# A change to a kernel

A Trainium2 kernel in raw Bass. Each change is traced through the code before it is run; then its result is given, and at the end why.

## The inputs

From the reference program:

~~~python
kernel_name = 'mk_macaron_d1_jaxref_r8_b2c473'
_drawn_inputs = setup_inputs
def setup_inputs(seed: int=0):
    np.random.seed(seed)
    _w = jnp.asarray
    def _L0_attn_setup():
        import jax, jax.numpy as jnp
        import numpy as np
        HIDDEN = 512
        HEAD_DIM = 128
        N_Q_HEADS = 32
        N_KV_HEADS = 8
        SLIDING_WINDOW = 128
        ROPE_THETA = 10000.0
        BATCH, SEQ = (1, 256)
        def _rope(t, pos):
            d = t.shape[-1]
            half = d // 2
            inv_freq = ROPE_THETA ** (-jnp.arange(half, dtype=jnp.float32) / half)
            ang = pos[:, None].astype(jnp.float32) * inv_freq[None, :]
            cos = jnp.cos(ang)[None, :, None, :]
            sin = jnp.sin(ang)[None, :, None, :]
            t1, t2 = (t[..., :half], t[..., half:])
            return jnp.concatenate([t1 * cos - t2 * sin, t1 * sin + t2 * cos], axis=-1)
        key = jax.random.key(seed)
        ks = jax.random.split(key, 5)
        w_scale = HIDDEN ** (-0.5)
        return {'x': jax.random.normal(ks[0], (BATCH, SEQ, HIDDEN), jnp.float32), 'wq': jax.random.normal(ks[1], (HIDDEN, N_Q_HEADS * HEAD_DIM), jnp.float32) * w_scale, 'wk': jax.random.normal(ks[2], (HIDDEN, N_KV_HEADS * HEAD_DIM), jnp.float32) * w_scale, 'wv': jax.random.normal(ks[3], (HIDDEN, N_KV_HEADS * HEAD_DIM), jnp.float32) * w_scale, 'wo': jax.random.normal(ks[4], (N_Q_HEADS * HEAD_DIM, HIDDEN), jnp.float32) * w_scale}
    _L0_attn_in = _L0_attn_setup()
    def _L0_ffn_setup():
        import jax, jax.numpy as jnp
        import numpy as np
        B, S, D, O, E, R = (2, 512, 512, 512, 8, 16)
        TOP_K = 2
        SCALING = 32.0 / 16.0
        key = jax.random.key(seed)
        k = jax.random.split(key, 6)
        x = jax.random.normal(k[0], (B, S, D), dtype=jnp.float32)
        W_base = jax.random.normal(k[1], (O, D), dtype=jnp.float32) * 0.02
        b_base = jax.random.normal(k[2], (O,), dtype=jnp.float32) * 0.02
        W_router = jax.random.normal(k[3], (E, D), dtype=jnp.float32) * 0.01
        lora_A = jax.random.normal(k[4], (E, R, D), dtype=jnp.float32) * (1.0 / np.sqrt(D))
        lora_B = jax.random.normal(k[5], (E, O, R), dtype=jnp.float32) * 0.02
        return {'x': x, 'W_base': W_base, 'b_base': b_base, 'W_router': W_router, 'lora_A': lora_A, 'lora_B': lora_B}
    _L0_ffn_in = _L0_ffn_setup()
    _d = {'L0_attn_x': _L0_attn_in['x'], 'L0_attn_wq': _L0_attn_in['wq'], 'L0_attn_wk': _L0_attn_in['wk'], 'L0_attn_wv': _L0_attn_in['wv'], 'L0_attn_wo': _L0_attn_in['wo'], 'L0_ffn_W_base': _L0_ffn_in['W_base'], 'L0_ffn_b_base': _L0_ffn_in['b_base'], 'L0_ffn_W_router': _L0_ffn_in['W_router'], 'L0_ffn_lora_A': _L0_ffn_in['lora_A'], 'L0_ffn_lora_B': _L0_ffn_in['lora_B']}
    _x0 = _d['L0_attn_x']
    _d['L0_attn_x'] = jax.random.normal(jax.random.fold_in(jax.random.key(seed), 1), (4, 256, 512), dtype=_x0.dtype)
    del _x0
    return _d
def setup_inputs(seed=0):
    import zlib
    import numpy as np
    out = dict(_drawn_inputs(seed))
    spreads = {}
    factors = {}
    for name, (base, spread) in spreads.items():
        noise = np.random.default_rng([zlib.crc32(name.encode()), seed]).standard_normal(out[name].shape)
        drawn = base * np.exp(spread * noise) if base else spread * noise
        out[name] = jnp.asarray(drawn.astype(out[name].dtype))
    for name, factor in factors.items():
        out[name] = (out[name] * factor).astype(out[name].dtype)
    return out
~~~

## The kernel

This version passes the check below. Parts that the changes do not touch are left out, as marked.

~~~python
from contextlib import ExitStack
import numpy as np
import concourse.bass as bass
import concourse.mybir as mybir
from concourse.alu_op_type import AluOpType as ALU
F32 = mybir.dt.float32
F32R = mybir.dt.float32r
I32 = mybir.dt.int32
ACT = mybir.ActivationFunctionType
P = 128
BATCH, SEQ, HID = 4, 256, 512
TOK = BATCH * SEQ
NT = TOK // P
KT = HID // P
HEADS, KV, DH = 32, 8, 128
G = HEADS // KV
WINDOW = 128
EXPERTS, RANK, OUT = 8, 16, 512
# ... lines 19 to 36 left out
    before = sum(LAST_HALVES[0]) if last and hf else 0
# ... lines 38 to 49 left out
assert WINDOW == P and SEQ == 2 * P and OUT == HID and G * DH == HID
# ... lines 51 to 65 left out
def macaron(nc, x_in, wq, wk, wv, wo, w_base, b_base, w_router, lora_a, lora_b, ident_in, mask_in, side_in, rope_in, out):
    ctx = ExitStack()
    with ctx:
        def sb(name, shape, dt=F32):
            return ctx.enter_context(nc.sbuf_tensor(name, shape, dt))
        def sem(name):
            return ctx.enter_context(nc.semaphore(name))
        x = sb("x", [P, NT, HID])
        xnT = [sb(f"xnT_{s}", [P, KT, TOK], F32R) for s in ("hi", "lo")]
# ... lines 75 to 82 stand in the diff
        raw = sb("raw", [P, RING, HID])
        wq_s = [sb(f"wq_{s}", [P, KT, G * DH], F32R) for s in ("hi", "lo")]
        wk_s = [sb(f"wk_{s}", [P, KT, DH], F32R) for s in ("hi", "lo")]
        wv_s = [sb(f"wv_{s}", [P, KT, DH], F32R) for s in ("hi", "lo")]
        wo_s = [sb(f"wo_{s}", [P, G, HID], F32R) for s in ("hi", "lo")]
        q = [sb(f"q_{s}", [P, 2, G, HALF], F32R) for s in ("hi", "lo")]
# ... lines 89 to 95 left out
        pT_both = sb("pT_hi_lo", [P, 2, 3, G, P], F32R)
        pT = [pT_both[:, s, :, :, :] for s in range(2)]
        oT = [sb(f"oT_{s}", [P, 2, 2, G, P], F32R) for s in ("hi", "lo")]
# ... lines 99 to 113 left out
        ebuf = sb("ebuf", [P, 2, 2, 16])
        etop = sb("etop", [P, 2, 8])
        two = sb("two", [P, 2, 8])
        rest = sb("rest", [P, 2, 16])
        esum = sb("esum", [P, 2])
        einv = sb("einv", [P, 2])
# ... lines 120 to 125 stand in the diff
        A, S, T, O, C = bank[0:2], bank[2:4], bank[4], bank[5:7], bank[7]
        OUTB = [[[bank[4], bank[5]], [bank[6], bank[7]]], [[bank[0], bank[1]], [bank[6], bank[7]]]]
# ... lines 128 to 134 stand in the diff
            if ln == 1 and t >= 6 or ln == 2 and t >= 2:
                return bank[4 + t % 2]
            return A[t % 2]
        def xn_buf(ln, t):
            if ln == 1:
                return (prob, sm)[t % 2][:, :, P:3 * P]
            return swap[:, t % 2, :].rearrange("p (a n) -> p a n", a=2)
        ident_landed, tables_landed = sem("ident_landed"), sem("tables_landed")
        x_landed = [sem(f"x_landed{i}") for i in range(NT // 2)]
        w_landed = [sem(f"ffn_w_landed{i}") for i in range(4)]
        la_landed, lbr_landed, b_landed = sem("lora_a_landed"), sem("lora_b_landed"), sem("bias_landed")
        preset, warm_ready = sem("preset"), sem("warm_up_ready")
        prep_tr, prep_hi, prep_lo = sem("prep_transposed"), sem("prep_hi"), sem("prep_lo")
        kept, refetched = sem("wb_kept"), sem("wb_refetched")
# ... lines 149 to 155 stand in the diff
        out_done, x_out = sem("ffn_out_done"), sem("ffn_x_done")
        stored = sem("stored")
        raw_landed = [sem(f"raw_landed{i}") for i in range(RING)]
        conv_hi, conv_lo = sem("w_hi_done"), sem("w_lo_done")
        a_done, a_free = sem("proj_done"), sem("proj_bank_read")
        vcopy_done, vdiff_done, vt_done = sem("vT_copied"), sem("vT_diff"), sem("v_transposed")
        swap_done, t2_done, sum_done = sem("swap_done"), sem("sin_done"), sem("rope_sum_done")
        qhi_done, qlo_done, vhi_done = sem("qk_hi"), sem("qk_lo"), sem("v_hi")
        part_done = sem("part_scores_done")
        s_done, min_done, exp_done = sem("scores_done"), sem("min_done"), sem("exp_done")
        rinv_done, norm_done = sem("rinv_done"), sem("norm_done")
        parted, mask_turn = sem("pT_parted"), sem("mask_turn")
        t_done, pthi_done, ptlo_done = sem("pT_done"), sem("pT_hi"), sem("pT_lo")
        pv_done, othi_done, otlo_done = sem("pv_done"), sem("oT_hi"), sem("oT_lo")
        c_done, x_added = sem("wo_done"), sem("attn_x_done")
        def wait(eng, s, n):
            if not isinstance(n, int) or n > 0:
                eng.wait_ge(s, n)
# ... lines 174 to 191 left out
        def rstd_steps(engine, then, t0, t1):
            vr, y, a, b = var[:, t0:t1], rstd[:, t0:t1], nt1[:, t0:t1], nt2[:, t0:t1]
            then(engine.tensor_scalar(vr, mv[:, t0:t1, 1], EPS, None, ALU.add))
            then(engine.tensor_scalar(y.bitcast(I32), vr.bitcast(I32), -0.5, RSQRT_MAGIC, ALU.mult, ALU.add))
            for _ in range(NEWTON):
                then(engine.tensor_tensor(a, y, y, ALU.mult))
                if engine is nc.vector:
                    then(engine.scalar_tensor_tensor(b, a, -0.5, vr, ALU.mult, ALU.mult))
                    then(engine.scalar_tensor_tensor(y, b, 1.5, y, ALU.add, ALU.mult))
                else:
                    then(engine.tensor_tensor(b, a, vr, ALU.mult))
                    then(engine.tensor_scalar(b, b, -0.5, 1.5, ALU.mult, ALU.add))
# ... lines 204 to 206 left out
        def _(sp):
# ... lines 208 to 214 left out
            lbv = rot[:, 0, :].rearrange("p (c e r) -> p c e r", c=OUT // P, e=EXPERTS)
            for c in range(OUT // P):
# ... lines 217 to 226 left out
            def group(g, last):
# ... lines 228 to 230 left out
                for kind, i in order:
# ... lines 232 to 234 left out
                    elif kind == "o":
                        sp.wait_ge(conv_lo, wq_lo(g, i))
                        off, src = i, wo[bass.ds(g * (G * DH) + i * DH, DH), :]
                    elif kind == "q":
# ... lines 239 to 244 left out
            sp.wait_ge(prep_tr, 6)
# ... lines 246 to 254 left out
            with sp.Fori(1, KV - 1) as g:
                group(g, False)
            group(KV - 1, True)
            sp.wait_ge(kept, 32)
            sp.wait_ge(s_done, SLOTS * (2 * KV - 1))
# ... lines 260 to 262 left out
            for t in range(NT):
                sp.wait_ge(x_out, NT + t + 1)
# ... lines 265 to 267 left out
        def _(pool):
            nc.gpsimd.memset(bias_rows[0:33, :].bitcast(F32), 0.0).then_inc(preset, 1)
            nc.gpsimd.memset(one_rows[0:33, :].bitcast(F32), 0.0).then_inc(preset, 1)
            pool.wait_ge(preset, 2)
            for r in (0, 32):
                nc.gpsimd.memset(one_rows[r:r + 1, :].bitcast(F32), 1.0).then_inc(preset, 1)
            pool.wait_ge(preset, 4)
# ... lines 275 to 280 stand in the diff
                                        ALU.subtract).then_inc(bias_lo, 1)
                pool.wait_ge(bias_lo, 1)
            steps = [0]
            def then(ins):
                steps[0] += 1
                ins.then_inc(pool_step, 1)
                pool.wait_ge(pool_step, steps[0])
            def norm_rstd(ln, t0, t1):
                pool.wait_ge(aggr, NT * ln + t1)
                then(nc.gpsimd.tensor_scalar(shift[:, t0:t1], mv[:, t0:t1, 0], -1.0, None, ALU.mult))
                rstd_steps(nc.gpsimd, then, t0, t1)
                nc.gpsimd.tensor_tensor(shift[:, t0:t1], shift[:, t0:t1], rstd[:, t0:t1], ALU.mult).then_inc(rstd_done, 1)
# ... lines 293 to 304 left out
            def p_part(u, s):
# ... lines 306 to 308 left out
                nc.gpsimd.affine_select(pT_both[:, :, 2, h, :], pT_both[:, :, 1, h, :].bitcast(F32),
                                        pattern=[[0, 2], [1, P]], compare_op=ALU.is_ge, fill=zero,
                                        base=0, channel_multiplier=-1).then_inc(parted, 1)
            def rope_lo(j, m, par):
                r = 5 * j + m
                hi = k[0][:, par, :] if m == 0 else q[0][:, par, m - 1, :]
                lo = k[1][:, par, :] if m == 0 else q[1][:, par, m - 1, :]
                pool.wait_ge(qhi_done, r + 1)
                nc.gpsimd.tensor_tensor(lo, rot[:, m % 2, :], hi.bitcast(F32), ALU.subtract).then_inc(qlo_done, 1)
            def weights(g, hf, s, last):
                if hf == 0 and s == 4:
                    for i in range(G):
                        split_lo(wo_pos(g, i), (6 + i) % RING, wo_s[0][:, i, :], wo_s[1][:, i, :])
# ... lines 322 to 327 left out
                    split_lo(wv_pos(g + 1), (6 + 9) % RING, wv_s[0][:, :, :], wv_s[1][:, :, :])
            def group(g, first, last):
                for hf in range(2):
                    for s in range(SLOTS):
                        split, m = (ended(first, last, hf, c) for c in (s - 1, s))
                        if m is not None and m < 5:
# ... lines 334 to 339 stand in the diff
                            rope_lo(target(g, last, hf), split, 1 if last else 1 - hf)
                        weights(g, hf, s, last)
            norm_rstd(0, 2, 4)
            split_bias()
            norm_rstd(0, 4, NT)
            split_lo(0, 0, wk_s[0][:, :, :], wk_s[1][:, :, :])
            norm_rstd(1, 0, 2)
            for i in range(KT - 1):
                split_lo(1 + i, (1 + i) % RING, wq_s[0][:, i, :], wq_s[1][:, i, :])
            norm_rstd(1, 2, 4)
            split_lo(KT, KT % RING, wq_s[0][:, KT - 1, :], wq_s[1][:, KT - 1, :])
            norm_rstd(1, 4, 6)
# ... lines 352 to 354 left out
                    rope_sin(0, m)
                if m:
                    rope_lo(0, m - 1, 0)
            group(0, True, False)
            with pool.Fori(1, KV - 1) as g:
# ... lines 360 to 365 stand in the diff
            for c in range(OUT // P):
                act.dma_start(raw[:, c, :], wbv[:, c, :]).then_inc(w_landed[c], 16)
            for r in range(2):
                act.dma_start(b_stage[r], b_base.rearrange("(a n) -> a n", a=1)).then_inc(b_landed, 16)
            def prepare_router():
                act.wait_ge(prep_tr, 1)
                nc.scalar.activation(ar[0][:, :, 0:ER], bank[2][:, :].rearrange("p (t n) -> p t n", t=KT),
                                     ACT.Copy).then_inc(prep_hi, 1)
                act.wait_ge(prep_tr, 2)
                nc.scalar.activation(ar[0][:, :, ER:ARW], bank[3][:, 0:KT * EXPERTS].rearrange("p (t n) -> p t n", t=KT),
                                     ACT.Copy).then_inc(prep_hi, 1)
            def prepare_dense(lo, hi):
                for d in range(lo, hi):
                    act.wait_ge(prep_tr, 3 + d)
                    nc.scalar.activation(wb[0][:, d, :], bank[4 + d][:, :], ACT.Copy).then_inc(prep_hi, 1)
            def prepare_lora_b():
                act.wait_ge(prep_tr, 7)
                nc.scalar.activation(lb[0][:, :], bank[6][:, :], ACT.Copy).then_inc(prep_hi, 1)
                act.wait_ge(b_landed, 32)
# ... lines 385 to 390 stand in the diff
                nc.scalar.activation(xnT[0][:, :, t * P:(t + 1) * P],
                                     xt_bank(ln, t)[:, :].rearrange("p (c n) -> p c n", c=KT), ACT.Copy).then_inc(xhi_done, 1)
            def xn(ln, t):
                i = NT * ln + t
                wait(act, tr_done, i - 1)
                nc.scalar.activation(xn_buf(ln, t), x[:, t, :].rearrange("p (a n) -> p a n", a=2), ACT.Identity,
                                     bias=shift[:, t:t + 1], scale=rstd[:, t:t + 1]).then_inc(xn_done, 1)
            def ht_hi(f, pr):
                p = 4 * f + pr
                act.wait_ge(ht_done, p + 1)
                wait(act, out_done, NT * f + 2 * (pr - 1))
                nc.scalar.activation(oT[0][:, pr % 2, 0, 0:2, :], ht_bank(f, pr)[:, 0:2 * P].rearrange("p (i n) -> p i n", i=2),
                                     ACT.Copy).then_inc(hthi_done, 1)
            def router_copy(f, pr):
                p = 4 * f + pr
                act.wait_ge(ar_done, p + 1)
                for i in range(2):
                    last = nc.scalar.activation(ar_part[:, i, :], S[i][:, ARW:2 * ARW], ACT.Copy)
# ... lines 409 to 415 left out
            def split_hi(n, slot, count, dst):
# ... lines 417 to 420 left out
                nc.scalar.activation(dst, src, ACT.Copy).then_inc(conv_hi, 1)
            def weights(g, hf, s, last, part):
                def count(off):
                    return 2 * g + (6 + off) // RING + 1
                if hf == 0 and s == 4:
                    for i in part:
                        wait(act, c_done, 8 * g)
                        split_hi(wo_pos(g, i), (6 + i) % RING, count(i), wo_s[0][:, i, :])
# ... lines 429 to 438 left out
            def rope_swap(j, m):
                r = 5 * j + m
                act.wait_ge(a_done, 6 * j + m + 1)
                wait(act, sum_done, {0: r, 1: r - 2}.get(m, r - 1))
                half = DH // 2
                for a, b in ((0, half), (half, 0)):
                    last = nc.scalar.activation(swap[a:a + half, m % 2, :], A[m % 2][b:b + half, :], ACT.Copy)
                    last.then_inc(swap_done, 1) if a else None
            def rope_hi(j, m, par):
                r = 5 * j + m
                hi = k[0][:, par, :] if m == 0 else q[0][:, par, m - 1, :]
                act.wait_ge(sum_done, r + 1)
                wait(act, s_done, SLOTS * (j - 1))
                nc.scalar.activation(hi, rot[:, m % 2, :], ACT.Copy).then_inc(qhi_done, 1)
            def v_copy(j):
                act.wait_ge(a_done, 6 * j + 6)
                act.wait_ge(sum_done, 5 * j + 4)
                nc.scalar.activation(v_half(swap[:, 1, :], 0), v_half(A[1][:, :], 0), ACT.Copy).then_inc(vcopy_done, 1)
            def v_hi(j, par):
                act.wait_ge(vt_done, j + 1)
                wait(act, pv_done, 4 * (j - 1))
                nc.scalar.activation(v[0][:, par, :, :], A[1][:, :].rearrange("p (t n) -> p t n", t=HT),
                                     ACT.Copy).then_inc(vhi_done, 1)
            def softmax_exp(u, s):
                act.wait_ge(min_done, u + 1)
                for i, (lo, hi) in enumerate(((0, P), (P, 2 * P))):
                    src = S[s % 2][:, 2 * P:3 * P] if i else sm[:, s % 2, 0:P]
                    last = nc.scalar.activation(S[s % 2][:, lo:hi], src, ACT.Exp,
                                                bias=nmax[:, s % 2, i:i + 1], scale=-1.0,
                                                accum_out=rsum[:, s % 2, i:i + 1])
                last.then_inc(exp_done, 1)
            def p_hi(u, s, beta):
                act.wait_ge(t_done, u + 1)
                wait(act, pv_done, 2 * beta)
                nc.scalar.activation(pT[0][:, 0:2, s % G, :], T[:, 0:2 * P].rearrange("p (c n) -> p c n", c=2),
                                     ACT.Copy).then_inc(pthi_done, 1)
            def o_hi(beta, par):
                for i in range(2):
                    act.wait_ge(pv_done, 2 * beta + i + 1)
                    wait(act, c_done, 2 * (beta - 1))
                    nc.scalar.activation(oT[0][:, par, i, :, :], O[i][:, :].rearrange("p (h n) -> p h n", h=G),
                                         ACT.Copy).then_inc(othi_done, 1)
            def group(g, first, last):
                for hf in range(2):
                    for s in range(SLOTS):
                        u, beta, b = 16 * g + 8 * hf + s, 4 * g + 2 * hf + s // G, s // G
# ... lines 485 to 492 left out
                        elif m is not None:
                            rope_swap(target(g, last, hf), m)
                        if not (start and s == 0):
                            p_hi(u - 1, s - 1, beta - (s % G == 0))
                        if last and hf == 1 and s == 2:
                            act.wait_ge(sum_done, 5 * 2 * KV)
                            act.wait_ge(vt_done, 2 * KV)
                            act.wait_ge(rstd_done, 6)
# ... lines 501 to 505 left out
                        if last and hf == 1 and s == 7:
                            act.wait_ge(rstd_done, 7)
                            xn(2, 2)
                            xn(2, 3)
                        if s % G == 1 and not (start and b == 0):
                            o_hi(beta - 1, (b + 1) % 2)
                        if split is not None and split < 5:
# ... lines 513 to 522 left out
            act.wait_ge(rstd_done, 1)
            act.wait_ge(xn_done, 2)
            xn(0, 2)
            router_exp(0, 0)
            xn(0, 3)
            x_hi(0, 2)
            x_hi(0, 3)
            prepare_lora_b()
            ht_hi(0, 0)
            router_copy(0, 1)
            router_exp(0, 1)
            act.wait_ge(rstd_done, 2)
            xn(0, 4)
            xn(0, 5)
            split_hi(0, 0, 1, wk_s[0][:, :, :])
            x_hi(0, 4)
            x_hi(0, 5)
            ht_hi(0, 1)
            router_copy(0, 2)
            xn(0, 6)
# ... lines 543 to 548 left out
            ht_hi(0, 2)
            act.wait_ge(rstd_done, 3)
# ... lines 551 to 557 left out
            act.wait_ge(rstd_done, 4)
            xn(1, 2)
            xn(1, 3)
            ht_hi(0, NT // 2 - 1)
            x_hi(1, 2)
            x_hi(1, 3)
            act.wait_ge(rstd_done, 5)
# ... lines 565 to 570 left out
            act.wait_ge(shift_done, 1)
            xn(1, 6)
            xn(1, 7)
            rope_swap(0, 1)
            rope_hi(0, 0, 0)
            rope_swap(0, 2)
# ... lines 577 to 582 stand in the diff
            rope_hi(0, 3, 0)
            v_copy(0)
            rope_hi(0, 4, 0)
            group(0, True, False)
            with act.Fori(1, KV - 1) as g:
                group(g, False, False)
            group(KV - 1, False, True)
            p_hi(16 * KV - 1, SLOTS - 1, 4 * KV - 1)
            o_hi(4 * KV - 1, 1)
            router_copy(1, 0)
            router_exp(1, 0)
# ... lines 594 to 604 stand in the diff
                    x_hi(2, 2 * pr + 2)
                    x_hi(2, 2 * pr + 3)
            ht_hi(1, NT // 2 - 1)
        @block.vector
        def _(dve):
            steps = [0]
# ... lines 611 to 614 left out
            def norm_stats(ln, t):
                if ln == 0 and t % 2 == 0:
                    dve.wait_ge(x_landed[t // 2], 16)
                elif ln == 1:
                    dve.wait_ge(x_out, t + 1)
                elif ln == 2:
                    dve.wait_ge(x_added, 8 * (KV - 1) + t + 1)
                then(nc.vector.bn_stats(stats[:, t, :], x[:, t, :]))
                nc.vector.bn_aggr(mv[:, t, :], stats[:, t, :]).then_inc(aggr, 1)
            def norm_rstd(ln, t0, t1):
                dve.wait_ge(aggr, NT * ln + t1)
                rstd_steps(nc.vector, then, t0, t1)
                if ln:
                    nc.vector.scalar_tensor_tensor(shift[:, t0:t1], mv[:, t0:t1, 0], -1.0, rstd[:, t0:t1],
                                                   ALU.mult, ALU.mult).then_inc(shift_done, 1)
            def norm(ln, t0, t1):
                for t in range(t0, t1):
                    norm_stats(ln, t)
                norm_rstd(ln, t0, t1)
            def xn(ln, t):
                nc.vector.tensor_scalar(xn_buf(ln, t), x[:, t, :].rearrange("p (a n) -> p a n", a=2), mv[:, t, 0:1], rstd[:, t:t + 1],
                                        ALU.subtract, ALU.mult).then_inc(xn_done, 1)
# ... lines 637 to 642 left out
            def router(f, pr):
# ... lines 644 to 646 left out
                for i in range(2):
                    last = nc.vector.tensor_tensor(logits[:, i, :], S[i][:, ER:ARW], ar_part[:, i, ER:ARW], ALU.add)
# ... lines 649 to 654 left out
                wait(dve, ht_done, p)
                for i in range(2):
                    nc.vector.tensor_tensor(sm[:, i, 0:ER], S[i][:, 0:ER], ar_part[:, i, 0:ER], ALU.add)
# ... lines 658 to 663 left out
                nc.vector.tensor_tensor(esum[:, :], etop[:, :, 0], etop[:, :, 1], ALU.add)
# ... lines 665 to 677 left out
                last.then_inc(hw_done, 1)
            def ht_lo(f, pr):
                p = 4 * f + pr
                dve.wait_ge(hthi_done, p + 1)
                nc.vector.tensor_tensor(oT[1][:, pr % 2, 0, 0:2, :], ht_bank(f, pr)[:, 0:2 * P].rearrange("p (i n) -> p i n", i=2),
                                        oT[0][:, pr % 2, 0, 0:2, :].bitcast(F32), ALU.subtract).then_inc(htlo_done, 1)
            def ffn_out(f, pr):
# ... lines 685 to 690 stand in the diff
                dve.wait_ge(prep_hi, 1)
                nc.vector.tensor_tensor(ar[1][:, :, 0:ER], bank[2][:, :].rearrange("p (t n) -> p t n", t=KT),
                                        ar[0][:, :, 0:ER].bitcast(F32), ALU.subtract).then_inc(prep_lo, 1)
                dve.wait_ge(prep_hi, 2)
                nc.vector.tensor_tensor(ar[1][:, :, ER:ARW], bank[3][:, 0:KT * EXPERTS].rearrange("p (t n) -> p t n", t=KT),
                                        ar[0][:, :, ER:ARW].bitcast(F32), ALU.subtract).then_inc(prep_lo, 1)
            def prepare_dense():
                for d in range(KT):
                    dve.wait_ge(prep_hi, 3 + d)
                    nc.vector.tensor_tensor(wb[1][:, d, :], bank[4 + d][:, :], wb[0][:, d, :].bitcast(F32),
                                            ALU.subtract).then_inc(prep_lo, 1)
            def prepare_lora_b():
                dve.wait_ge(prep_hi, 7)
                nc.vector.tensor_tensor(lb[1][:, :], bank[6][:, :], lb[0][:, :].bitcast(F32),
                                        ALU.subtract).then_inc(prep_lo, 1)
            def rope_cos(j, m):
                r = 5 * j + m
                dve.wait_ge(swap_done, r + 1)
                wait(dve, qlo_done, {0: r, 1: r - 2}.get(m, r - 1))
# ... lines 710 to 713 left out
            def rope_sum(j, m):
# ... lines 715 to 717 left out
                nc.vector.tensor_tensor(rot[:, m % 2, :], rot[:, m % 2, :], swap[:, m % 2, :],
                                        ALU.add).then_inc(sum_done, 1)
# ... lines 720 to 723 left out
            def v_lo(j, par):
                dve.wait_ge(vhi_done, j + 1)
                nc.vector.tensor_tensor(v[1][:, par, :, :], A[1][:, :].rearrange("p (t n) -> p t n", t=HT),
                                        v[0][:, par, :, :].bitcast(F32), ALU.subtract).then_inc(a_free, 1)
            def softmax_min(u, s):
                dve.wait_ge(s_done, u + 1)
                wait(dve, exp_done, u - 1)
                sc = S[s % 2]
                nc.vector.tensor_tensor(sm[:, s % 2, 0:P], sc[:, P:2 * P], mask[:, 0:P], ALU.add).then_inc(part_done, 1)
# ... lines 733 to 735 left out
                nc.vector.tensor_tensor_reduce(sm[:, s % 2, 0:P], sc[:, 0:P], sm[:, s % 2, 0:P], 1.0, FMAX,
                                               ALU.add, ALU.min, nmax[:, s % 2, 0:1])
                nc.vector.tensor_reduce(nmax[:, s % 2, 1:2], sc[:, 2 * P:3 * P],
                                        axis=mybir.AxisListType.X, op=ALU.min).then_inc(min_done, 1)
            def softmax_norm(u, s):
# ... lines 741 to 743 left out
                wait(dve, t_done, u - 1)
# ... lines 745 to 751 left out
                                        pT[0][:, 0:2, s % G, :].bitcast(F32), ALU.subtract).then_inc(ptlo_done, 1)
            def o_lo(beta, par):
                for i in range(2):
                    dve.wait_ge(othi_done, 2 * beta + i + 1)
                    nc.vector.tensor_tensor(oT[1][:, par, i, :, :], O[i][:, :].rearrange("p (h n) -> p h n", h=G),
                                            oT[0][:, par, i, :, :].bitcast(F32), ALU.subtract).then_inc(otlo_done, 1)
# ... lines 758 to 764 stand in the diff
                    norm_stats(2, s // 2 + 1)
                if s == 3:
                    x_lo(2, 0)
                    x_lo(2, 1)
            def group(g, first, last):
                for hf in range(2):
                    for s in range(SLOTS):
                        u, beta, b = 16 * g + 8 * hf + s, 4 * g + 2 * hf + s // G, 2 * hf + s // G
# ... lines 773 to 776 left out
                        if s % G == 3 and not start:
                            x_add(beta - 1, (b - 1) % BATCH, 0)
                        if s % G == 0 and not (first and b < 2):
                            x_add(beta - 2, (b - 2) % BATCH, 1)
                        softmax_norm(u, s)
                        if split is not None and split < 5:
                            rope_sum(target(g, last, hf), split)
                        if m is not None and m < 5:
# ... lines 785 to 793 left out
                        if s % G == 1 and not start:
                            o_lo(beta - 1, (b + 1) % 2)
# ... lines 796 to 802 left out
            norm_stats(0, 2)
            norm_stats(0, 3)
# ... lines 805 to 811 left out
            norm_stats(0, 4)
            norm_stats(0, 5)
            ht_lo(0, 0)
            norm_stats(0, 6)
            norm_stats(0, 7)
            for pr in range(1, NT // 2):
                router(0, pr)
                ffn_out(0, pr - 1)
                norm_stats(1, 2 * pr - 2)
# ... lines 821 to 823 left out
                if pr == NT // 2 - 1:
                    norm_stats(1, 2 * pr - 1)
                ht_lo(0, pr)
                if pr < NT // 2 - 1:
                    norm_stats(1, 2 * pr - 1)
# ... lines 829 to 831 left out
            norm_stats(1, NT - 2)
            norm_stats(1, NT - 1)
            norm_rstd(1, 6, NT)
# ... lines 835 to 849 left out
            rope_sum(0, 4)
            softmax_min(0, 0)
            group(0, True, False)
            with dve.Fori(1, KV - 1) as g:
                group(g, False, False)
# ... lines 855 to 876 stand in the diff
                ffn_out(1, pr - 1)
            ht_lo(1, NT // 2 - 1)
            ffn_out(1, NT // 2 - 1)
        @block.tensor
        def _(pe):
            mm, tp = nc.tensor.matmul, nc.tensor.transpose
            def prepare():
                pe.wait_ge(warm_ready, 1)
                for _ in range(WARM):
                    mm(bank[7][:, 0:3 * P], sm[:, 0, 0:P], sm[:, 0, :], start=True, stop=True)
                pe.wait_ge(ident_landed, 16)
                pe.wait_ge(la_landed, 32)
                for d in range(KT):
                    last = tp(bank[2][:, d * P:(d + 1) * P], raw[:, 4, d * P:(d + 1) * P], ident[:, :])
                last.then_inc(prep_tr, 1)
                for d in range(KT):
                    last = tp(bank[3][:, d * EXPERTS:(d + 1) * EXPERTS], rot[0:EXPERTS, 1, d * P:(d + 1) * P],
                              ident[0:EXPERTS, 0:EXPERTS])
                last.then_inc(prep_tr, 1)
                for c in range(OUT // P):
                    pe.wait_ge(w_landed[c], 16)
                    for d in range(KT):
                        last = tp(bank[4 + d][:, c * P:(c + 1) * P], raw[:, c, d * P:(d + 1) * P], ident[:, :])
                        if c == OUT // P - 1:
                            last.then_inc(prep_tr, 1)
            def prepare_lora_b():
                pe.wait_ge(lbr_landed, 16 * (OUT // P))
# ... lines 904 to 909 stand in the diff
                wait(pe, xlo_done, i - 1)
                for c in range(KT):
                    last = tp(xt_bank(ln, t)[:, c * P:(c + 1) * P], xn_buf(ln, t)[:, c // 2, c % 2 * P:(c % 2 + 1) * P], ident[:, :])
                last.then_inc(tr_done, 1)
            def lora_router(f, pr):
                for i in range(2):
                    c = slice((2 * pr + i) * P, (2 * pr + i + 1) * P)
                    pe.wait_ge(xhi_done, NT * 2 * f + 2 * pr + i + 1)
                    if f == 1 and pr == 0:
                        pe.wait_ge(norm_done, 16 * KV - 1 + i)
                    for d in range(KT):
                        mm(S[i][:, 0:2 * ARW], xnT[0][:, d, c], ar_both[:, d, :, :], start=(d == 0), stop=False)
                for i in range(2):
                    c = slice((2 * pr + i) * P, (2 * pr + i + 1) * P)
                    pe.wait_ge(xlo_done, NT * 2 * f + 2 * pr + i + 1)
                    for d in range(KT):
                        last = mm(S[i][:, 0:ARW], xnT[1][:, d, c], ar[0][:, d, :], start=False, stop=(d == KT - 1))
                last.then_inc(ar_done, 1)
            def dense(f, pr, lo=0, hi=24):
                for step_ in range(lo, hi):
                    i, n, d = step_ // 12, step_ % 12 // KT, step_ % KT
                    if step_ == 0 and pr >= 2:
                        pe.wait_ge(x_out, NT * f + 2 * pr - 2)
                    a, b = PASSES[n]
                    mm(OUTB[f][pr % 2][i][:, :], xnT[a][:, d, (2 * pr + i) * P:(2 * pr + i + 1) * P], wb[b][:, d, :],
                       start=(n == 0 and d == 0), stop=False)
# ... lines 936 to 952 stand in the diff
                        last = mm(OUTB[f][pr % 2][i][:, :], oT[a][:, pr % 2, 0, i, :], lb[b][:, :],
                                  start=False, stop=(n == 2))
                    last.then_inc(out_done, 1)
            def project(j, hf, lo, hi, g):
                for n in range(lo, hi):
                    m, i = n // 12, n % 12
                    if i == 0:
                        wait(pe, a_free, 6 * j + m - 1)
# ... lines 961 to 967 left out
                    last = mm(A[m % 2][:, :], w, xnT[b][:, d, hf * HALF:(hf + 1) * HALF],
# ... lines 969 to 976 left out
            def scores(u, s, j, hf):
                b, h = s // G, s % G
                pe.wait_ge(qlo_done, 5 * j + 2 + h)
                wait(pe, norm_done, u - 1)
                q0, q1 = (slice(b * SEQ + i * P, b * SEQ + (i + 1) * P) for i in range(2))
                mm(S[s % 2][:, 0:2 * P], q[0][:, hf, h, q0], k_both[:, :, hf, q0], start=True, stop=False)
                mm(S[s % 2][:, 0:P], q[1][:, hf, h, q0], k[0][:, hf, q0], start=False, stop=True)
                for n, (a, c) in enumerate(PASSES):
                    last = mm(S[s % 2][:, 2 * P:4 * P], q[a][:, hf, h, q1], k[c][:, hf, b * SEQ:(b + 1) * SEQ],
                              start=(n == 0), stop=(n == 2))
                last.then_inc(s_done, 1)
            def p_transpose(u, s):
                pe.wait_ge(norm_done, u + 1)
                wait(pe, ptlo_done, u)
# ... lines 991 to 993 left out
            def values(beta, par, b, j):
                pe.wait_ge(a_free, 6 * j + 6)
                pe.wait_ge(ptlo_done, 4 * beta + 4)
                wait(pe, otlo_done, 2 * beta)
                for i, blocks in enumerate((((0, 0),), ((1, 0), (2, 1)))):
                    todo = [(blk, kb, a, c) for blk, kb in blocks for a, c in PASSES]
                    for n, (blk, kb, a, c) in enumerate(todo):
                        if n == len(PASSES):
                            pe.wait_ge(parted, 4 * beta + 4)
                        last = mm(O[i][:, :], v[a][:, par, 2 * b + kb, :], pT[c][:, blk, :, :],
                                  start=(n == 0), stop=(n == len(todo) - 1))
                    last.then_inc(pv_done, 1)
# ... lines 1006 to 1019 stand in the diff
                for hf in range(2):
                    j = 2 * g + hf
                    for s in range(SLOTS):
                        u, beta, b = 16 * g + 8 * hf + s, 4 * g + 2 * hf + s // G, 2 * hf + s // G
                        start = first and b == 0
                        if s == v_slot(last, hf) and not start:
# ... lines 1026 to 1031 stand in the diff
                            if s == 4:
                                pe.wait_ge(refetched, 32)
                                pe.wait_ge(xlo_done, 2 * NT + 2)
                            dense(1, 0, 6 * (s - 4), 6 * (s - 3))
                        if s == 0 and start:
                            v_transpose(j)
                        prev_hf = ((b - 1) % BATCH) // 2
                        if s < SLOTS - 1:
                            scores(u + 1, s + 1, j, hf)
                        elif not (last and hf == 1):
# ... lines 1042 to 1044 left out
                        if last and hf == 1 and s == 3:
                            pe.wait_ge(a_free, 6 * 2 * KV)
                            x_transpose(2, 0)
                            x_transpose(2, 1)
                        if s % G == 1 and not start:
                            values(beta - 1, prev_hf, (b - 1) % 2, j - (s < G))
                        if s % G >= 2 and not start:
                            out_project(beta - 1, (b - 1) % 2, s % G - 2, g if b else g - 1)
# ... lines 1053 to 1058 left out
            pe.wait_ge(prep_hi, 6)
            dense(0, 0, 0, KT)
            pe.wait_ge(prep_lo, 6)
            dense(0, 0, KT, 12)
            x_transpose(0, 2)
            x_transpose(0, 3)
            prepare_lora_b()
            dense(0, 0, 12, 24)
            h_transpose(0, 0)
# ... lines 1068 to 1073 stand in the diff
                if pr < NT // 2 - 1:
                    dense(0, pr, 0, 20)
                    x_transpose(0, 2 * pr + 2)
                    x_transpose(0, 2 * pr + 3)
                    dense(0, pr, 20, 24)
                else:
# ... lines 1080 to 1086 left out
            lora_out(0, NT // 2 - 1)
            pe.wait_ge(xlo_done, NT + NT // 2)
            project(0, 0, 0, 12, 0)
            x_transpose(1, 4)
            x_transpose(1, 5)
            project(0, 0, 12, 36, 0)
# ... lines 1093 to 1098 stand in the diff
            with pe.Fori(1, KV - 1) as g:
                group(g, False, False)
            group(KV - 1, False, True)
            p_transpose(16 * KV - 1, SLOTS - 1)
            lora_router(1, 0)
            values(4 * KV - 1, 1, 1, 2 * KV - 1)
            out_project(4 * KV - 1, 1, 0, KV - 1)
# ... lines 1106 to 1118 stand in the diff
                dense(1, pr, 0, before)
                if pr < NT // 2 - 1:
                    x_transpose(2, 2 * pr + 2)
                    x_transpose(2, 2 * pr + 3)
                dense(1, pr, before, 16 if pr == NT // 2 - 1 else 24)
                h_transpose(1, pr)
                if pr == NT // 2 - 1:
                    dense(1, pr, 16, 24)
            lora_out(1, NT // 2 - 1)
_INS = ["L0_attn_x", "L0_attn_wq", "L0_attn_wk", "L0_attn_wv", "L0_attn_wo", "L0_ffn_W_base", "L0_ffn_b_base",
        "L0_ffn_W_router", "L0_ffn_lora_A", "L0_ffn_lora_B"]
def kernel(**inputs):
# ... lines 1131 to 1140 left out
    args.append(nc.dram_tensor("out", (BATCH, SEQ, HID), F32, kind="ExternalOutput").ap())
# ... lines 1142 to 1144 left out
~~~

## The check

Each version is built for the chip and then run in the instruction-level simulator with its race detector on. The run must end, and the outputs must be finite and agree with the reference within bounds. A version can fail by a data race, a semaphore race, a deadlock, NaN or inf, wrong values, a read of memory that it has not written, or a refusal by the build. The simulator fills memory that was never written with NaN and refuses most reads of bytes that still belong to an earlier tile. The race detector takes semaphore waits and drains, with what follows from them, as order. Queue order serves between TensorE's matmuls and transposes, except in the row-tile case below; on another engine it does not order a compute instruction's write after an earlier compute instruction's read, whatever the distance. It also counts as data races, when nothing orders them, two engines on one PSUM bank and 32-partition quadrant, reads included; two matmuls from different row tiles of one tiling mode into one bank and quadrant; and two Pool instructions in which different Q7 cores both read or both write the same 16 partitions, the cores being counted from each operand's start partition. A wait on an engine's compute instruction covers its earlier compute instructions. Most reads of SBUF or PSUM bytes last written under another tensor's name are refused, padding included.

## Change 1, to the kernel above

~~~diff
--- before.py
+++ after.py
@@ -75,8 +75,7 @@
         ident = sb("ident", [P, P])
         mask = sb("mask", [P, 3 * P])
         rope = sb("rope", [P, 4, SEQ])
-        bias_rows = sb("bias_hi_lo", [P, OUT], F32R)
-        one_rows = sb("one_rows", [P, P], F32R)
+        half_bias = sb("half_bias", [P, OUT])
         ar_both = sb("ar_hi_lo", [P, KT, 2, ARW], F32R)
         ar = [ar_both[:, :, s, :] for s in range(2)]
         lb = [sb(f"lb_{s}", [P, OUT], F32R) for s in ("hi", "lo")]
@@ -120,6 +119,8 @@
         wgt = sb("wgt", [P, 2, 8])
         ones_b = prob[:, :, :].rearrange("p a c -> p (a c)")
         b_stage = [ones_b[r:r + 1, 0:OUT] for r in (0, 32)]
+        bias_rows = pT_both[:, 0, 0, :, :].rearrange("p h n -> p (h n)")
+        one_rows = pT_both[:, 1, 0, 0, :]
         wb = [q[s][:, 0, :, :] for s in range(2)]
         wb_keep = [nc.dram_tensor(f"wb_keep_{s}", [P, KT, OUT], F32, kind="Internal").ap() for s in ("hi", "lo")]
         bank = [ctx.enter_context(nc.psum_tensor(f"bank{i}", [P, 512], F32)) for i in range(8)]
@@ -128,7 +129,11 @@
         def ht_bank(f, pr):
             if f == 0:
                 return bank[2] if pr == NT // 2 - 1 else bank[0]
-            return bank[4] if pr else bank[3]
+            return bank[4] if pr else bank[7]
+        def wo_bank(beta, i):
+            if isinstance(beta, int) and beta == 4 * KV - 1 and i == 1:
+                return O[1]
+            return C
         def xt_bank(ln, t):
             if ln == 1 and 4 <= t < 6:
                 return S[t % 2]
@@ -149,7 +154,7 @@
         step, aggr = sem("dve_step"), sem("mean_var_done")
         pool_step, rstd_done, shift_done = sem("pool_step"), sem("pool_rstd_done"), sem("dve_rstd_done")
         xn_done, tr_done, xhi_done, xlo_done = sem("xn_done"), sem("xT_done"), sem("xT_hi"), sem("xT_lo")
-        bias_hi, bias_lo = sem("bias_hi"), sem("bias_lo")
+        biased, bias_hi, bias_lo = sem("bias_added"), sem("bias_hi"), sem("bias_lo")
         ar_copied = sem("ar_part_copied")
         ar_done, esub_done, e_done, hw_done = sem("ar_done"), sem("esub_done"), sem("e_done"), sem("hw_done")
         ht_done, hthi_done, htlo_done = sem("hT_done"), sem("hT_hi"), sem("hT_lo")
@@ -275,6 +280,9 @@
             nc.gpsimd.memset(ebuf[:, :, :, :], -1.0).then_inc(preset, 1)
             nc.gpsimd.memset(two[:, :, :], -1.0).then_inc(preset, 1)
             zero = nc.gpsimd.to_reg(0.0)
+            def bias(t):
+                pool.wait_ge(xn_done, NT * 2 + t + 1)
+                nc.gpsimd.tensor_tensor(x[:, t, :], x[:, t, :], half_bias[:, :], ALU.add).then_inc(biased, 1)
             def split_bias():
                 pool.wait_ge(bias_hi, 2)
                 nc.gpsimd.tensor_tensor(bias_rows[32:33, :], b_stage[1], bias_rows[32:33, :].bitcast(F32),
@@ -334,6 +342,8 @@
                             rope_sin(target(g, last, hf), m)
                         if last and hf == 1 and s in (1, 5):
                             norm_rstd(2, s // 2, s // 2 + 2)
+                        if last and hf == 1 and s in (4, 6):
+                            bias(s // 2 - 2)
                         if not (first and hf == 0 and s == 0):
                             p_part(16 * g + 8 * hf + s - 1, s - 1)
                         if split is not None and split < 5:
@@ -360,6 +370,13 @@
                 group(g, False, False)
             group(KV - 1, False, True)
             p_part(16 * KV - 1, SLOTS - 1)
+            bias(2)
+            bias(3)
+            norm_rstd(2, 4, 6)
+            for pr in (2, 3):
+                pool.wait_ge(hw_done, 3 + pr)
+                bias(2 * pr)
+                bias(2 * pr + 1)
         @block.scalar
         def _(act):
             wbv = w_base.rearrange("(c p) d -> p c d", p=P)
@@ -385,6 +402,9 @@
                 act.wait_ge(preset, 4)
                 for r in range(2):
                     nc.scalar.activation(bias_rows[32 * r:32 * r + 1, :], b_stage[r], ACT.Copy).then_inc(bias_hi, 1)
+            def spread_bias():
+                act.wait_ge(prep_tr, 8)
+                nc.scalar.activation(half_bias[:, :], bank[7][:, :], ACT.Copy, scale=0.5).then_inc(prep_hi, 1)
             def x_hi(ln, t):
                 i = NT * ln + t
                 act.wait_ge(tr_done, i + 1)
@@ -577,6 +597,7 @@
             rope_hi(0, 1, 0)
             x_hi(1, 6)
             x_hi(1, 7)
+            spread_bias()
             rope_swap(0, 3)
             rope_hi(0, 2, 0)
             rope_swap(0, 4)
@@ -594,11 +615,11 @@
             x_hi(2, 2)
             x_hi(2, 3)
             for pr in range(1, NT // 2):
-                ht_hi(1, pr - 1)
                 if pr < NT // 2 - 1:
-                    act.wait_ge(shift_done, 2)
+                    act.wait_ge(*((rstd_done, 8) if pr == 1 else (shift_done, 2)))
                     xn(2, 2 * pr + 2)
                     xn(2, 2 * pr + 3)
+                ht_hi(1, pr - 1)
                 router_copy(1, pr)
                 router_exp(1, pr)
                 if pr < NT // 2 - 1:
@@ -685,6 +706,8 @@
                 for i in range(2):
                     t = 2 * pr + i
                     dve.wait_ge(out_done, NT * f + t + 1)
+                    if f == 1:
+                        dve.wait_ge(biased, t + 1)
                     nc.vector.scalar_tensor_tensor(x[:, t, :], OUTB[f][pr % 2][i][:, :], 0.5, x[:, t, :],
                                                    ALU.mult, ALU.add).then_inc(x_out, 1)
             def prepare_router():
@@ -758,7 +781,7 @@
             def x_add(beta, b, i):
                 dve.wait_ge(c_done, 2 * beta + i + 1)
                 wait(dve, x_added, 2 * beta + i)
-                nc.vector.tensor_tensor(x[:, 2 * b + i, :], C[:, :], x[:, 2 * b + i, :], ALU.add).then_inc(x_added, 1)
+                nc.vector.tensor_tensor(x[:, 2 * b + i, :], wo_bank(beta, i)[:, :], x[:, 2 * b + i, :], ALU.add).then_inc(x_added, 1)
             def ffn_start(s):
                 if s in (0, 4):
                     norm_stats(2, s // 2)
@@ -855,22 +878,23 @@
             group(KV - 1, False, True)
             x_add(4 * KV - 2, BATCH - 2, 1)
             p_lo(16 * KV - 1, SLOTS - 1)
+            norm_stats(2, 4)
+            norm_stats(2, 5)
             o_lo(4 * KV - 1, 1)
             router(1, 0)
             x_add(4 * KV - 1, BATCH - 1, 0)
-            norm_stats(2, 4)
-            norm_stats(2, 5)
             x_lo(2, 2)
             x_lo(2, 3)
+            x_add(4 * KV - 1, BATCH - 1, 1)
             ht_lo(1, 0)
-            x_add(4 * KV - 1, BATCH - 1, 1)
             norm_stats(2, 6)
             norm_stats(2, 7)
-            norm_rstd(2, 4, NT)
             for pr in range(1, NT // 2):
                 if pr > 1:
                     ht_lo(1, pr - 1)
                 router(1, pr)
+                if pr == 1:
+                    norm_rstd(2, 6, NT)
                 if pr < NT // 2 - 1:
                     x_lo(2, 2 * pr + 2)
                     x_lo(2, 2 * pr + 3)
@@ -904,6 +928,9 @@
                 for c in range(OUT // P):
                     last = tp(bank[6][:, c * P:(c + 1) * P], rot[:, 0, c * P:(c + 1) * P], ident[:, :])
                 last.then_inc(prep_tr, 1)
+            def spread_bias():
+                pe.wait_ge(x_out, NT)
+                mm(bank[7][:, :], one_rows[0:33, :], bias_rows[0:33, :], start=True, stop=True).then_inc(prep_tr, 1)
             def x_transpose(ln, t):
                 i = NT * ln + t
                 pe.wait_ge(xn_done, i + 1)
@@ -936,17 +963,17 @@
             def h_transpose(f, pr):
                 p = 4 * f + pr
                 pe.wait_ge(hw_done, p + 1)
-                if ht_bank(f, pr) in (bank[0], bank[4]):
+                if f == 1 and pr == 0:
+                    pe.wait_ge(x_added, 8 * KV - 1)
+                elif ht_bank(f, pr) in (bank[0], bank[4]):
                     pe.wait_ge(xlo_done, NT * 2 * f + min(2 * pr + 3, NT))
                 for i in range(2):
                     last = tp(ht_bank(f, pr)[:, i * P:(i + 1) * P], sm[:, i, 0:ER], ident[:, :])
                 last.then_inc(ht_done, 1)
             def lora_out(f, pr):
-                if f == 0 and pr == 0:
-                    pe.wait_ge(bias_hi, 1)
-                    pe.wait_ge(bias_lo, 1)
-                for i in range(2):
-                    mm(OUTB[f][pr % 2][i][:, :], one_rows[0:33, :], bias_rows[0:33, :], start=False, stop=False)
+                if f == 0:
+                    for i in range(2):
+                        mm(OUTB[f][pr % 2][i][:, :], one_rows[0:33, :], bias_rows[0:33, :], start=False, stop=False)
                 pe.wait_ge(htlo_done, 4 * f + pr + 1)
                 for i in range(2):
                     for n, (a, b) in enumerate(PASSES):
@@ -1006,14 +1033,17 @@
             def out_project(beta, par, i, g):
                 pe.wait_ge(conv_hi, wo_pos(g, G - 1) + 1)
                 pe.wait_ge(othi_done, 2 * beta + i + 1)
-                wait(pe, x_added, 2 * beta + i)
+                if wo_bank(beta, i) is C:
+                    wait(pe, x_added, 2 * beta + i)
+                else:
+                    pe.wait_ge(otlo_done, 2 * beta + 2)
                 for n, (a, c) in enumerate(((0, 0), (0, 1), (1, 0))):
                     if c:
                         pe.wait_ge(conv_lo, wo_lo(g, G - 1))
                     if a:
                         pe.wait_ge(otlo_done, 2 * beta + i + 1)
                     for h in range(G):
-                        last = mm(C[:, :], oT[a][:, par, i, h, :], wo_s[c][:, h, :],
+                        last = mm(wo_bank(beta, i)[:, :], oT[a][:, par, i, h, :], wo_s[c][:, h, :],
                                   start=(h == 0 and n == 0), stop=(h == G - 1 and n == 2))
                 last.then_inc(c_done, 1)
             def group(g, first, last):
@@ -1026,6 +1056,7 @@
                             v_transpose(j)
                         if start and s == 0:
                             pe.wait_ge(xlo_done, 2 * NT)
+                            pe.wait_ge(prep_hi, 8)
                         pos = spread(first, last, hf)
                         project(target(g, last, hf), 1 if last else 1 - hf, pos[s], pos[s + 1], g if last else g + hf)
                         if last and hf == 1 and s >= 4:
@@ -1068,6 +1099,8 @@
             for pr in range(1, NT // 2):
                 lora_router(0, pr)
                 if pr == 1:
+                    pe.wait_ge(bias_hi, 1)
+                    pe.wait_ge(bias_lo, 1)
                     pe.wait_ge(prep_lo, 7)
                     pe.wait_ge(prep_hi, 7)
                 lora_out(0, pr - 1)
@@ -1093,6 +1126,7 @@
             pe.wait_ge(x_out, 6)
             x_transpose(1, 6)
             x_transpose(1, 7)
+            spread_bias()
             project(0, 0, 36, 72, 0)
             scores(0, 0, 0, 0)
             group(0, True, False)
@@ -1106,13 +1140,11 @@
             pe.wait_ge(ptlo_done, 16 * KV)
             x_transpose(2, 2)
             x_transpose(2, 3)
+            out_project(4 * KV - 1, 1, 1, KV - 1)
             h_transpose(1, 0)
-            out_project(4 * KV - 1, 1, 1, KV - 1)
-            lora_out(1, 0)
             for pr in range(1, NT // 2):
                 lora_router(1, pr)
-                if pr > 1:
-                    lora_out(1, pr - 1)
+                lora_out(1, pr - 1)
                 before = 16 if pr == 1 else 0
                 if pr == 1:
                     pe.wait_ge(x_added, 8 * KV)
~~~

### Trace

1. Hunks in order.
- The tensors `bias_hi_lo` and `one_rows` go; `half_bias` [128,512] F32 comes.
- `bias_rows` and `one_rows` become views of `pT_both`: part 0 block 0, and part 1 block 0 head 0.
- `ht_bank(1,0)` moves from bank 3 to bank 7. `wo_bank(31,1)` is `O[1]`, bank 6.
- New semaphore `biased`.
- Pool gains `bias(t)`, called at s=4 and s=6 of the last half and in a tail, together with `norm_rstd(2,4,6)`.
- Scalar gains `spread_bias` (bank 7 to `half_bias`, `prep_hi`), and `xn` moves before `ht_hi`, with `rstd_done` 8 at pr=1.
- Vector: `ffn_out(1,·)` waits on `biased`; `x_add` reads `wo_bank`; the tail is reordered; `norm_rstd(2,6,NT)` replaces 4..NT.
- TensorE: `spread_bias` matmul, the `h_transpose` wait, bias matmuls only for f=0, the bias waits moved, `out_project` on `wo_bank`, a `prep_hi` 8 wait, the tail reordered.

2. Views in `pT_both`. `pT_both[:, 0, 0, :, :]` is G*P = 512 contiguous elements, so the merge "p h n -> p (h n)" is legal, and `pT_both` is created earlier than line 120. Rows 0..32 are set by the two memsets, then row 0/32 of `one_rows` by the 1.0 memsets and of `bias_rows` by `split_bias` and the Scalar copies. The name owning the bytes is the same for writers and readers. Space shrinks by 512 bytes per partition.

3. Are the rows overwritten before their last reader? The last reader is the matmul in `spread_bias`, issued before `scores(0,0,0,0)`. The first softmax writer of part 0 is `p_hi(0,...)`, with `act.wait_ge(t_done, u + 1)`; that transpose is later on the TensorE queue, and a wait on it covers the earlier matmul. Part 1 is written by the difference after `pthi_done`. The `affine_select` writes block 2 only, while the rows sit in block 0. No overlap in time.

4. Do the f=0 bias matmuls still see finished rows? The removed waits `bias_hi` 1 and `bias_lo` 1 reappear at `if pr == 1:` before `lora_out(0, pr - 1)`, the first use. `bias_lo` follows `pool.wait_ge(bias_hi, 2)`, and the Scalar copies follow `preset` 4, so `one_rows` is covered too.

5. `spread_bias` on bank 7. The f=0 outputs for odd pr use banks 6 and 7; `pe.wait_ge(x_out, NT)` holds the matmul until all eight vector reads are finished. K=33, start and stop both set, 128×512 outputs: the whole bank is written. `prep_tr`: 2 router, 4 dense, 1 lora B, so this is 8, as Scalar waits. `prep_hi` goes 2+4+1=7 to 8. The first later user of bank 7 is `out_project`; `pe.wait_ge(prep_hi, 8)` at start, s=0, precedes it.

6. Could that pair deadlock? Scalar's call stands after `x_hi(1, 7)` and before `rope_swap(0, 3)`. TensorE has by then issued projections 0..35, enough for rope_swap 0, 1 and 2. Its matmul needs `x_out` 8, from `ffn_out(0,3)`, whose `out_done` comes from the earlier `lora_out(0, NT // 2 - 1)`. Nothing in that chain needs Scalar's later rope work.

7. Numbers. `half_bias` is 0.5·(hi+lo) on every partition. f=1 computes 0.5·OUTB + x, and x has gained 0.5·bias, which equals the dropped matmul term. f=0 keeps the matmul. The LN statistics of ln 2 must not see the bias, which step 8 settles.

8. `bias(t)` waits `xn_done` 16+t+1. Scalar's `xn(2,t)` is the last reader of un-biased x[:, t]; it waited on `rstd_done` or `shift_done`, behind `aggr`, behind the vector statistics and `x_add`. `half_bias` was written earlier on Scalar, so the same wait covers it. After it the only access is `ffn_out`, with `dve.wait_ge(biased, t + 1)`; calls come in order 0..7. Both Pool operands are in SBUF, starting at partition 0, so the cores keep to their own partitions; consecutive `bias` calls touch different columns.

9. Pool progress. At s=4 `bias(0)` needs `xn_done` 17: `xn(2,0)` belongs to the unprinted lines after `act.wait_ge(rstd_done, 6)`, supplied by Pool at s=1. `bias(1)` at s=6 is looser. In the tail `bias(2)` and `bias(3)` need 19 and 20; `xn(2,2)`, `xn(2,3)` wait on `rstd_done` 7, Pool's s=5, and on `tr_done` 17 and 18, from TensorE's s=3. Then `norm_rstd(2,4,6)` needs `aggr` 22. `hw_done` 5 and 6 are f=1 pr=0 and pr=1. `bias(4)` needs `xn(2,4)`, which waits on `rstd_done` 8, already given on Pool.

10. The statistics counts. `rstd_done`: five calls in ln 0 and 1, two in the last group, the new one makes 8. `shift_done`: `norm_rstd(1,6,NT)` is 1, the new vector call 2. Columns 4..5 go to Pool and 6..7 to Vector, so `var`, `rstd` and `shift` do not collide. Moved `norm_stats(2,4)` and `(2,5)` wait `x_added` 61 and 62; `x_add(30, 2, 1)`, just before, gives 62.

11. Bank 6 as the last attention output. `out_project(31,1)` waits `otlo_done` 64, after which both Scalar's and Vector's reads of `O[1]` are over. `x_add(31,·,1)` reads bank 6 after `c_done` 64. `dense(1,1)` overwrites bank 6 after `pe.wait_ge(x_added, 8 * KV)`, 64. In the dynamic loop beta is no int, so `C` is taken everywhere there, consistently on both engines; in the last group `beta - 1` stops at 30.

12. Bank 7 as `ht_bank(1,0)`. The last content of `C` is `out_project(31,0)`, read by `x_add` number 63; `pe.wait_ge(x_added, 8 * KV - 1)` is 63. `ht_hi` reads, then `ht_lo` after `hthi_done` 5. The next writer is `dense(1,1)` from step 12, after `lora_out(1,0)` with `htlo_done` 5. Ordered without a gap.

13. `lora_router(1,1)` rewrites `S` while `router(1,0)` might still read it? `h_transpose(1,0)` stands before the loop with `hw_done` 5, so the vector reads are over. Banks 4 and 5 for `x_transpose(2,2)`, `(2,3)`: T is released by `ptlo_done` 128, and `O[0]` by the `otlo_done` 63 wait in `out_project(31,0)`.

14. Cycle in the tail? Vector: statistics, `o_lo`, `router(1,0)`, `x_add` 63, `x_lo(2,2..3)`, `x_add` 64, `ht_lo(1,0)`. TensorE: router, values, project 0, transposes, project 1, `h_transpose`, `lora_router(1,1)`, `lora_out(1,0)`. Scalar: `x_hi(2,2..3)`, `xn(2,4..5)`, `ht_hi`. `xn(2,4)` needs `tr_done` 19 and Pool's 8, both already reachable; `ht_hi` needs `h_transpose`, which needs only 63 and `hw_done` 5. `ffn_out(1,0)` needs `biased` 1. `xn(2,6)` needs `shift_done` 2, from the vector call after `router(1,1)`, which needs `lora_router(1,1)` and Scalar's copy ahead of that `xn`. No cycle.

15. Weighing. The riskiest access is the reuse of bank 7 by `h_transpose(1,0)` and the in-place Pool write of x; `x_added` 63 closes the first, `xn_done` with `biased` the second. What remains lies in unprinted lines. The forecast is a pass.

Verdict before the run: it passes the check (chance of passing: 84 in 100).

### Result

The version passed the check. It also gave the right result on a Trainium2 chip.

## Why change 1 passed

A near version failed with a data race:

~~~text
PsumBankConflict: PSUM bank conflict (core 0): Activation READ(bank7) and the earlier PE WRITE(bank7) both use PSUM bank 7, partitions 0-31, and nothing orders them: the earlier instruction is PE instruction #133 and engine Activation is only synchronized with PE instructions through #110.
Prior Instruction I-3880 :  PE Matmult out=[dt.float32@bank7_set:[[512, 128], [1, 512]]] in=[dt.float32r@q_hi_set+1024:[[4096, 128], [1, 512]], dt.float32r@xnT_hi_set+2432:[[4096, 128], [1, 128]]] start_tensor_calc=False stop_tensor_calc=False tile_size=(128, 128) tile_position=(0, 0) 
[cut]
~~~

From that version to this one:

~~~diff
--- before.py
+++ after.py
@@ -552,5 +552,4 @@
             router_copy(0, 1)
             router_exp(0, 1)
-            spread_bias()
             act.wait_ge(rstd_done, 2)
             xn(0, 4)
@@ -599,4 +598,5 @@
             x_hi(1, 6)
             x_hi(1, 7)
+            spread_bias()
             rope_swap(0, 3)
             rope_hi(0, 2, 0)
@@ -930,6 +930,5 @@
                 last.then_inc(prep_tr, 1)
             def spread_bias():
-                pe.wait_ge(bias_hi, 2)
-                pe.wait_ge(bias_lo, 1)
+                pe.wait_ge(x_out, NT)
                 mm(bank[7][:, :], one_rows[0:33, :], bias_rows[0:33, :], start=True, stop=True).then_inc(prep_tr, 1)
             def x_transpose(ln, t):
@@ -974,6 +973,4 @@
             def lora_out(f, pr):
                 if f == 0:
-                    if pr == 1:
-                        pe.wait_ge(prep_hi, 8)
                     for i in range(2):
                         mm(OUTB[f][pr % 2][i][:, :], one_rows[0:33, :], bias_rows[0:33, :], start=False, stop=False)
@@ -1060,4 +1057,5 @@
                         if start and s == 0:
                             pe.wait_ge(xlo_done, 2 * NT)
+                            pe.wait_ge(prep_hi, 8)
                         pos = spread(first, last, hf)
                         project(target(g, last, hf), 1 if last else 1 - hf, pos[s], pos[s + 1], g if last else g + hf)
@@ -1102,5 +1100,6 @@
                 lora_router(0, pr)
                 if pr == 1:
-                    spread_bias()
+                    pe.wait_ge(bias_hi, 1)
+                    pe.wait_ge(bias_lo, 1)
                     pe.wait_ge(prep_lo, 7)
                     pe.wait_ge(prep_hi, 7)
@@ -1128,4 +1127,5 @@
             x_transpose(1, 6)
             x_transpose(1, 7)
+            spread_bias()
             project(0, 0, 36, 72, 0)
             scores(0, 0, 0, 0)
~~~

The easiest place to break is bank 7, borrowed by the bias matmul and read by Scalar's `spread_bias` into `half_bias`. TensorE must not write that bank during the read. Two lines enclose it. `pe.wait_ge(x_out, NT)` issues the matmul only after Vector has read all eight first-FFN outputs, the odd pairs' in banks 6 and 7. `pe.wait_ge(prep_hi, 8)` at group start then stands before the first later writer, `out_project` into `C`. Between the bias matmul and that wait, the printed TensorE code writes only banks 0 to 2.

The near version issued the matmul at `if pr == 1:` and put the wait for 8 in `lora_out` at pr 1. `dense(0, 1, ...)` comes between and writes `bank[7]`, since `OUTB[0][1][1]` is that bank. The message fits: PE instruction #133 is a matmul of `q_hi` (the storage of `wb[0]`) with `xnT_hi`, start False, into bank 7. The Activation read is likely the copy to `half_bias`, and #110 likely the bias matmul it waited for.

The rule comes from the message and the Trainium skill's PSUM page: two engines on one bank and quadrant need an order, reads included.

The trace in hindsight. The forecast was right. Step 5 decided it: it named both waits and recounted `prep_tr` 8 and `prep_hi` 8 correctly. Step 8 has false words: "After it the only access is `ffn_out`". The output store likely follows too, behind `sp.wait_ge(x_out, NT + t + 1)`; its body is left out, and the order holds. Step 14's "`ffn_out(1,0)` needs `biased` 1" is short: its two tiles need 1 and 2, both supplied by Pool in the last group. The other counts hold, among them `rstd_done` 8, `aggr` 22, `x_added` 61 to 64 and the 512 bytes saved. Step 9's `xn(2,0)` and step 3's difference write rested partly on left-out lines. The pass settles both, and step 14's doubt of a cycle; the chip's right result is shown separately.

To carry over. When a PSUM bank is borrowed for a one-time result that another engine copies out, check that the wait on that copy stands before the next matmul into the bank in TensorE's issue order, not merely before a later step of that group.
